# A change to a kernel

A Trainium2 kernel in Tile. Each change is traced through the code before it is run; then its result is given, and at the end why.

## The inputs

The reference program's inputs, by name, type and shape:

~~~text
x: float32 [4, 56, 56, 256]
L0_conv_wq: float32 [256, 256]
L0_conv_bq: float32 [256]
L0_conv_wk: float32 [256, 256]
L0_conv_bk: float32 [256]
L0_conv_wv: float32 [256, 256]
L0_conv_bv: float32 [256]
L0_conv_wo: float32 [256, 256]
L0_conv_bo: float32 [256]
L1_conv_global_feat: float32 [8, 256]
L1_conv_pos: float32 [8, 1024, 3]
L1_conv_W_adj: float32 [256, 256]
L1_conv_W_aff: float32 [256, 256]
L1_conv_b_aff: float32 [256]
L1_conv_ln_gamma: float32 [256]
L1_conv_ln_beta: float32 [256]
L2_conv_w_qkv: float32 [256, 768]
L2_conv_b_qkv: float32 [768]
L2_conv_w_proj: float32 [256, 256]
L2_conv_b_proj: float32 [256]
L2_conv_rpb0: float32 [4, 13, 13]
L2_conv_rpb1: float32 [4, 13, 13]
L3_conv_qkv_weight: float32 [768, 256]
L3_conv_qkv_bias: float32 [768]
L3_conv_proj_weight: float32 [256, 256]
L3_conv_proj_bias: float32 [256]
L3_conv_rel_bias_table: float32 [169, 8]
L3_conv_rel_index: int32 [2401]
~~~

## The kernel

This version passes the check below. Parts that the changes do not touch are left out, as marked.

~~~python
from contextlib import ExitStack
import numpy as np
import concourse.bass as bass
import concourse.tile as tile
from concourse import mybir
from concourse._compat import with_exitstack
from concourse.masks import make_identity
FP = mybir.dt.float32
I32 = mybir.dt.int32
AF = mybir.ActivationFunctionType
ALU = mybir.AluOpType
AX = mybir.AxisListType
# ... lines 13 to 15 left out
T = S * S
C = 256
P = 128
CC = C // P
# ... lines 20 to 22 left out
NCH = 7
CH = T // NCH
# ... lines 25 to 52 left out
    at = 0
# ... lines 54 to 68 left out
    out, at = {}, 0
# ... lines 70 to 78 left out
    out, at = {}, 0
# ... lines 80 to 99 left out
    for (a, b), (y0, (x0, x1), (r0, nr), (c0, n), nk, second, at) in types.items():
# ... lines 101 to 141 left out
def fused_blocks(ctx: ExitStack, tc: tile.TileContext, d: dict):
    nc = tc.nc
    out = d["out"]
    const = ctx.enter_context(tc.tile_pool(name="const", bufs=1))
# ... lines 146 to 173 left out
    bv0, bv2, bv3, baff, gamma, beta = (bc[:, i, :] for i in range(6))
# ... lines 175 to 197 left out
    with tc.tile_pool(name="setup", bufs=1) as sp:
        def toeplitz(dst, src, n, rows_q, first, mask):
# ... lines 200 to 205 left out
            for h in range(4):
# ... lines 207 to 211 left out
                step = 512 // n
                for k in range(0, nk, step):
# ... lines 214 to 217 left out
                    mv = mk.rearrange("p (k c) -> p k c", c=n)
                    mv = mv.to_broadcast([QT, kk, n]) if mv.shape[1] == 1 else mv[:, k:k + kk, :]
# ... lines 220 to 258 left out
    def group_stats(pool):
        st = pool.tile([P, CC, NCH, 6], FP, name="gn_st")
        mv = pool.tile([P, CC, 2], FP, name="gn_mv")
# ... lines 262 to 267 left out
        pm = ps_m()
# ... lines 269 to 278 left out
    def normalise(dst, src, gst, h):
        nc.vector.tensor_scalar(dst, src, gst[:, h, 0:1], gst[:, h, 1:2], ALU.subtract, ALU.mult)
    def project(w, col, rhs, n):
        pm = ps_m()
# ... lines 283 to 307 left out
            at = pool.tile([KP, 4 * QT], FP, tag="at", name="at", bufs=3)
# ... lines 309 to 338 left out
    def layer0():
        with tc.tile_pool(name="l0", bufs=1) as big, tc.tile_pool(name="l0w", bufs=2) as pool:
# ... lines 341 to 349 left out
                xn = pool.tile([P, CC, 8, PAD], FP, tag="xn", name="xn0")
# ... lines 351 to 371 left out
                xn = pool.tile([P, CC, 8 * PAD], FP, tag="xn", name="xnq0")
# ... lines 373 to 393 left out
    def layer1():
        with tc.tile_pool(name="l1", bufs=1) as big, tc.tile_pool(name="l1w", bufs=2) as pool:
# ... lines 396 to 398 left out
            for c in range(NCH):
                cols = slice(c * CH, (c + 1) * CH)
                x1 = pool.tile([P, CC, CH], FP, tag="x1", name="x1")
                sq = pool.tile([P, CC, CH], FP, tag="sq", name="sq", bufs=1)
# ... lines 403 to 421 left out
            for t in range(NT):
# ... lines 423 to 447 left out
                    at = pool.tile([QT, 4 * QT], FP, tag="at", name="at1", bufs=3)
# ... lines 449 to 465 left out
                mv = pool.tile([QT, 2], FP, tag="mv", name="mv1")
# ... lines 467 to 469 left out
                rstd = pool.tile([QT, 1], FP, tag="rstd", name="rstd")
                nc.gpsimd.tensor_tensor(rstd, mv[:, 1:2], mhalf[:QT, 0:1], ALU.pow)
                nc.vector.tensor_scalar(y, y, mv[:, 0:1], rstd, ALU.subtract, ALU.mult)
                nc.gpsimd.tensor_tensor(y, y, gamma[:QT], ALU.mult)
                nc.gpsimd.tensor_tensor(y, y, beta[:QT], ALU.add)
                nc.vector.scalar_tensor_tensor(y, y, 0.01, y, ALU.mult, ALU.max)
# ... lines 476 to 482 left out
    def layer2():
        with tc.tile_pool(name="l2", bufs=1) as big, tc.tile_pool(name="l2w", bufs=2) as pool:
# ... lines 485 to 494 left out
            for c in range(NCH):
                n = min(10, S - 8 * c)
                xn = pool.tile([P, CC, 10 * S], FP, tag="xn", name="xn2")
                for h in range(CC):
                    normalise(xn[:, h, :n * S], xT[:, h, 8 * c * S:(8 * c + n) * S], gst, h)
# ... lines 500 to 506 left out
                for t0 in range(0, len(tiles), 4):
                    pm = ps_m()
                    sizes = []
                    for j, (slot, r, nr) in enumerate(tiles[t0:t0 + 4]):
# ... lines 511 to 513 left out
                        sizes.append(nr * S)
# ... lines 515 to 522 left out
                for slot, r0, nr in sets:
                    xp = pool.tile([P, CC, 2, 2, 4 * G2], FP, tag="xp", name="xp2", bufs=1)
                    for h in range(CC):
                        for a in range(2):
                            src = xT[:, h, r0 * S:(r0 + 2 * nr) * S].rearrange("p (i a j b) -> p a b i j", a=2, b=2, j=G2)
                            normalise(xp[:, h, a, :, :nr * G2].rearrange("p b (i j) -> p b i j", j=G2), src[:, a], gst, h)
# ... lines 529 to 537 left out
            for g in range(NCH):
                xn = pool.tile([P, CC, 10 * S], FP, tag="xn", name="xnq2")
# ... lines 540 to 542 left out
                for h in range(CC):
                    normalise(xn[:, h, :CH], xT[:, h, g * CH:(g + 1) * CH], gst, h)
# ... lines 545 to 549 left out
                for i in range(4):
# ... lines 551 to 554 left out
                    elif t >= NT - 2:
# ... lines 556 to 561 left out
                    a, b = divmod(i, 2)
# ... lines 563 to 565 left out
                    elif g == NCH - 1:
# ... lines 567 to 573 left out
                    for head in range(0, 4, 2):
                        mk = m1 if nr1 == 8 else m1e[:, :, e1:e1 + 7, :]
                        attend(pool, 8 * S, head, (
# ... lines 577 to 579 left out
                            [(u * QT, n, lambda h, slot=slot, n=n: v1[:n, slot, h * HD:(h + 1) * HD])
                             for u, (slot, n) in enumerate(vt1)],
                        ), po, sums)
                    for head in range(4, 8, 2):
                        attend(pool, 8 * S, head, (
# ... lines 585 to 587 left out
                            [(u * QT, n, lambda h, slot=slot, n=n: v2[:n, a, b, slot, (h - 4) * HD:(h - 3) * HD])
                             for u, (slot, n) in enumerate(vt2)],
# ... lines 590 to 598 left out
    def layer3(store_rows):
        with tc.tile_pool(name="l3", bufs=1) as big, tc.tile_pool(name="l3w", bufs=2) as pool:
            gst = group_stats(big)
            for wr in range(8):
# ... lines 603 to 610 left out
                xn = pool.tile([P, CC, WC], FP, tag="xn", name="xn3")
                for h in range(CC):
                    for w, x in pieces(xn[:, h, :].rearrange("p (w i j) -> p w i j", i=7, j=7), h):
                        normalise(w, x, gst, h)
# ... lines 615 to 635 left out
                for head in range(0, NH, 2):
# ... lines 637 to 652 left out
                    nc.gpsimd.tensor_tensor(lg, lg, mx.to_broadcast([98, 2, 4, 98]), ALU.subtract)
# ... lines 654 to 660 left out
                        at = pool.tile([98, WC], FP, tag="at", name="at3", bufs=3)
# ... lines 662 to 676 left out
                for _, n, r0 in rows:
                    store_rows(r0, n)
    for b in range(NIMG):
# ... lines 680 to 685 left out
        layer1()
# ... lines 687 to 689 left out
def direct_blocks(ctx: ExitStack, tc: tile.TileContext, d: dict, watch):
    nc = tc.nc
    const = ctx.enter_context(tc.tile_pool(name="dconst", bufs=1))
    dram = ctx.enter_context(tc.tile_pool(name="ddram", bufs=1, space=bass.MemoryType.DRAM))
    ps = None
    no_step = lambda: None
    stream_of = [[d["x"][b] for b in range(NIMG)]]
    stream_of += [[dram.tile([C, T], FP, name=f"x{l}_{b}") for b in range(NIMG)] for l in range(1, 4)]
# ... lines 698 to 706 left out
    bv0, bv2, bv3, baff, gamma, beta = (bc[:, i, :] for i in range(6))
# ... lines 708 to 717 left out
    def psum_tile(tag, bufs, banks=1):
        shape = [P, 512] if banks == 1 else [P, banks, 512]
        return ps.tile(shape, FP, tag=tag, name="ps_" + tag, bufs=bufs)
# ... lines 721 to 727 left out
    parts_of = [NCH, NB0, NCH, 2 * NSB]
    raw = [[const.tile([P, CC, n, 6], FP, name=f"st{l}_{b}") for b in range(NIMG)] for l, n in enumerate(parts_of)]
    stats, pending = {}, []
    seen_parts = {}
    def add_stats(l, b, i, x):
        if l < 4:
# ... lines 734 to 736 left out
            if seen_parts[l, b] == parts_of[l]:
                pending.extend(group_stats(l, b))
    def group_stats(l, b):
        st = raw[l][b]
        mv = const.tile([P, CC, 2], FP, name=f"mv{l}_{b}")
        gst = const.tile([P, CC, 2], FP, name=f"gst{l}_{b}")
        dv = const.tile([P, CC], FP, name=f"dv{l}_{b}")
        def channels():
            for h in range(CC):
                nc.vector.bn_aggr(out=mv[:, h, :], in_=st[:, h].rearrange("p a b -> p (a b)"))
        def mean():
            pm = ps_m()
            nc.tensor.matmul(pm[:, :CC], lhsT=group, rhs=mv[:, :, 0], start=True, stop=True)
            nc.vector.tensor_copy(gst[:, :, 0], pm[:, :CC])
            nc.vector.tensor_tensor(dv, mv[:, :, 0], gst[:, :, 0], ALU.subtract)
            nc.vector.tensor_tensor(dv, dv, dv, ALU.mult)
            nc.vector.tensor_tensor(dv, dv, mv[:, :, 1], ALU.add)
# ... lines 754 to 762 left out
    def step_stats():
        if pending:
            pending.pop(0)()
    def known(l, b):
        while (l, b) not in stats:
            pending.pop(0)()
        return stats[l, b]
    def normalise(dst, src, gst, h):
        nc.vector.tensor_scalar(dst, src, gst[:, h, 0:1], gst[:, h, 1:2], ALU.subtract, ALU.mult)
    def project(w, col, rhs, n):
        pm = ps_m()
# ... lines 774 to 783 left out
        pm = ps_m()
# ... lines 785 to 793 left out
    def value_tiles(v, a, c, n, xn, w, bias, dst):
        t0, t1 = c * n // P, (c + 1) * n // P if (c + 1) * n < T else -(-T // P)
        pm = ps_m()
        sizes = [min(P, T - t * P) for t in range(t0, t1)]
        mine = sizes[2 * a:2 * a + 2]
        for j, k in enumerate(mine):
# ... lines 800 to 803 left out
        for k in sorted(set(mine)):
            js = [j for j, kj in enumerate(mine) if kj == k]
# ... lines 806 to 819 left out
    def attend_quads(pool, units):
        def logits(w):
# ... lines 822 to 824 left out
            for u, (k, q, *_) in enumerate(w["pieces"]):
# ... lines 826 to 833 left out
            nc.gpsimd.tensor_tensor(ev[1], ev[1], w["emask"].to_broadcast([nk, 2, nu * nq]), ALU.mult)
        def products(w):
            nk, nq = w["nk"], w["nq"]
            for k in range(2):
                for u, (_, _, v, start, stop) in enumerate(w["pieces"]):
# ... lines 839 to 843 left out
        held, done = None, no_step
        for w in units:
            logits(w)
            done()
            w["fill"]()
            if held:
                products(held)
                done = held["done"]
            held = w
        done()
        products(held)
        held["done"]()
    def attend_pairs(pool, units):
        def logits(w):
# ... lines 858 to 861 left out
            for i, (k, q, _) in enumerate(w["quads"]):
# ... lines 863 to 866 left out
            for a in range(2):
# ... lines 868 to 873 left out
                else:
                    nc.scalar.activation(ev, sv, AF.Exp)
                    nc.gpsimd.tensor_tensor(parts(ev), parts(ev), w["emask"], ALU.mult)
                w["e"].append(e)
# ... lines 878 to 884 left out
        def products(w):
            nk, nq = w["nk"], w["nq"]
            for k in range(2):
                for i, (_, _, v) in enumerate(w["quads"]):
# ... lines 889 to 895 left out
        held = None
        for w in units:
            logits(w)
            if held:
                both(held)
            w["fill"]()
            if held:
                products(held)
                held["done"]()
            held = w
        both(held)
        products(held)
        held["done"]()
    def spread(units, steps):
        n = len(units)
        for i, w in enumerate(units):
            mine = steps[i * len(steps) // n:(i + 1) * len(steps) // n]
            w["fill"] = lambda mine=mine: [f() for f in mine]
            yield w
    def lazily(make, i, n):
        made = []
        return [lambda k=k: (made or made.extend(make(i)), made[k]()) for k in range(n)]
    hr = lambda j: slice(j * HD, (j + 1) * HD)
    def layer0(early, big, pool, brief):
        types, width = tile_types()
        xs, looks = {}, {}
        def load(r, held=xs, tag="x"):
            b, g = divmod(r, NCH)
            held[r] = brief.tile([P, CC, CH], FP, tag=tag, name="x0", bufs=3 if tag == "x" else 4)
            nc.sync.dma_start(out=held[r], in_=tokens_of(0, b, g * CH, CH))
        def first_look(r):
            add_stats(0, *divmod(r, NCH), looks.pop(r))
        q = {(0, i): brief.tile([P, CC, BT], FP, tag="q", name="q0", bufs=6) for i in range(3)}
        for r in (3, 4, 5, 6, 0, 1, 2):
            load(r, *(() if r < 3 else (looks, "xs")))
# ... lines 931 to 934 left out
        known(0, 0)
# ... lines 936 to 947 left out
        def prepare(r):
            c = r % NCH
            xn = xns[r] = brief.tile([P, CC, CH + P // 2], FP, tag="xn", name="xn0")
            x = xs.pop(r)
            at = left(c, CH)
            for h in range(CC):
                normalise(xn[:, h, at:at + CH], x[:, h, :], known(0, r // NCH), h)
# ... lines 955 to 958 left out
            if 3 < r + 2 < NIMG * NCH:
                load(r + 2)
        def project_rows(r):
            b, g = divmod(r, NCH)
            xn = xns.pop(r)
            at = left(g, CH)
            v = brief.tile([P, 4, C], FP, tag="v", name="v0", bufs=1)
            def values(a):
                value_tiles(v, a, g, CH, xn, wv, bv0, vd[b])
# ... lines 968 to 974 left out
            def queries(m):
                pm = project(wq, m * P, lambda h: xn[:, h, at:at + CH], CH)
                y = 8 * g
                while y < 8 * (g + 1):
# ... lines 979 to 985 left out
            return [lambda f=f, m=m: f(m) for f in (values, keys, queries) for m in range(2)]
        def pair(r, t):
            b, g = divmod(r, NB0)
            ty = (tile_type(g, NB0), tile_type(t, NTC))
            (r0, _), (x0, x1) = key_range(TR * g, TR * (g + 1)), COLS[t:t + 2]
            _, _, (_, nr), _, nk, second, at = types[ty]
            c0, n = key_range(x0, x1)
            nq = TR * (x1 - x0)
            kk = (kE if t in (0, NTC - 1) else kI)[:, :, t // 2].rearrange("p q r c -> p q (r c)")
            qq = q[b, g].rearrange("p q (r c) -> p q r c", c=S)[:, :, :, x0:x1]
            box = {}
            def gather():
                box["o"] = psum_tile("o", 2)
                box["v"] = pool.tile([P, 2, C], FP, tag="vp", name="vp0", bufs=3)
                src = vd[b][:, :]
                for u, k0 in enumerate((0, second)):
                    for p, y, x, rows, cols in row_runs(k0, nk, n):
                        nc.sync.dma_start(out=box["v"][p:p + rows * cols, u, :], in_=bass.AP(
                            src.tensor, src.offset + ((r0 + y) * S + c0 + x) * C, [[S * C, rows], [C, cols], [1, C]]))
            def finish():
                pv = box["o"][:, :4 * nq].rearrange("p (q k c) -> p q k c", q=CC, c=nq)
                rs = pool.tile([P, CC * QT], FP, tag="rs", name="rs0")[:, :CC * nq]
                rv = rs.rearrange("p (q c) -> p q c", q=CC)
                if ty == (1, 1):
                    nc.vector.reciprocal(rv, pv[:, :, 1, :])
                else:
                    nc.vector.tensor_tensor(
                        rv, pv[:, :, 1, :],
                        outside[:, 3 * ty[0] + ty[1]:3 * ty[0] + ty[1] + 1, :nq].to_broadcast([P, CC, nq]), ALU.add)
                    nc.vector.reciprocal(rv, rv)
                seen_by_row(pool, rs, NTC * r + t)
                nc.vector.tensor_tensor(
                    attns[r].rearrange("p q (r c) -> p q r c", c=S)[:, :, :, x0:x1],
                    pv[:, :, 0, :].rearrange("p q (r c) -> p q r c", c=x1 - x0),
                    rs.rearrange("p (q r c) -> p q r c", q=CC, c=x1 - x0), ALU.mult)
            def quad(hq):
# ... lines 1022 to 1024 left out
                return (keys, lambda j: qq[hr(j), hq],
                        lambda j, u: box["v"][:nk, u, (4 * hq + j) * HD:(4 * hq + j + 1) * HD])
            m = [m0t[:nk, a:a + 1, at:at + 2 * nq].rearrange("p (o i) c -> p o i c", o=1).to_broadcast([nk, 2, 2, 2 * nq])
                 for a in range(2)]
            return dict(quads=[quad(0), quad(1)], nk=nk, nq=nq, mask=m[0], emask=m[1], first=gather, done=finish,
                        o=lambda k, i: box["o"][:, (2 * i + k) * nq:(2 * i + k + 1) * nq])
        def project_out(r):
            b, g = divmod(r, NB0)
            x = pool.tile([P, CC, BT], FP, tag="xr", name="xr0")
            nc.sync.dma_start(out=x, in_=tokens_of(0, b, g * BT, BT))
            def step(m):
                pm = project(wo, m * P, lambda h: attns[r][:, h, :], BT)
                nc.vector.scalar_tensor_tensor(x[:, m, :], pm, bo0[:, m:m + 1], x[:, m, :], ALU.add, ALU.add)
                if m:
                    add_stats(1, b, g, x)
                    nc.sync.dma_start(out=tokens_of(1, b, g * BT, BT), in_=x)
            return [lambda m=m: step(m) for m in range(CC)]
        def stream():
            n = NIMG * NCH
            rows = []
            for c in range(2, n):
                rows += lazily(project_rows, c, 6)
                rows.append(lambda c=c: prepare(c + 1) if c + 1 < n else None)
            look_at = {}
            for b in range(NIMG - 1):
                for i in range(NCH):
                    look_at.setdefault(NB0 * b + min(i // 2 + (b == 0), 3), []).append((b + 1) * NCH + i)
            gone = 0
            for r in range(NIMG * NB0):
                b, g = divmod(r, NB0)
                to = min(len(rows), (7 * (7 * r + 12)) // 8)
                steps, gone = rows[gone:to], to
                steps += [lambda i=i: first_look(i) for i in sorted(looks)]
                steps.append(lambda r=r: [load(i, looks, "xs") for i in look_at.get(r + 1, [])])
                for i in range(3 if g > 3 or g == 0 else 0):
                    steps.insert(2 * i, step_stats)
                if r:
                    steps += table[:3]
                    if len(table) in (1, 2, 3):
                        steps.append(tables.close)
                    del table[:3]
                    at = (len(steps) + 1) // 2
                    steps[at:at] = project_out(r - 1)
                attns[r] = pool.tile([P, CC, BT], FP, tag="attn", name="attn0")
                yield from spread([pair(r, t) for t in range(NTC)], steps)
        for r in range(3):
            prepare(r)
            if r == 0:
                load(3)
            if r < 2:
                for step in project_rows(r):
                    step()
# ... lines 1077 to 1081 left out
        for step in project_out(NIMG * NB0 - 1):
            step()
    def layer1(early, big, pool, late, next_layer):
        NB, REST = divmod(T, P)
        NC4 = NB // 4
        nonlocal m_bufs
        m_bufs = 1
        w_aff = weight(early, "waff", C)
        acc = big.tile([P, NB, C + 1], FP, name="acc")
        racc = big.tile([P, C + 1], FP, name="racc")
        xnT = big.tile([P, CC, (NB + 1) * P], FP, name="xnT")
        xw = big.tile([P, NB + 1, C + 1], FP, name="xw")
        xdr = big.tile([P, CC, P], FP, name="xdr")
        offd = big.tile([P, P], FP, name="offd")
        nc.vector.tensor_scalar(offd, ident, -1.0, 1.0, ALU.mult, ALU.add)
        nc.vector.memset(xw[:, :, C:], -1.0)
        def tokens(b, c, ps_a=ps_m):
            tiles = range(4 * c, min(4 * c + 4, NB + 1))
            k, m = P, len(tiles)
# ... lines 1101 to 1119 stand in the diff
                    for h in range(CC):
                        nc.tensor.matmul(pm[:k, i:i + 1], lhsT=sq[:, h, i * P:i * P + k], rhs=ones[:, 0:1],
                                         start=(h == 0), stop=(h == CC - 1))
                nc.vector.tensor_scalar_max(rn[:k, :m, 0], pm[:k, :m], TINY * TINY)
                nc.gpsimd.tensor_tensor(rn[:k, :m, 0], rn[:k, :m, 0], mhalf[:k, 0:1].to_broadcast([k, m]), ALU.pow)
                nc.gpsimd.tensor_tensor(
                    dg[:k, :m, :k], ident[:k, :k].rearrange("p (o q) -> p o q", o=1).to_broadcast([k, m, k]),
                    rn[:k, :m, :].to_broadcast([k, m, k]), ALU.mult)
            def values(i0):
                pm = ps_a()
                mm = min(2, m - i0)
                for i in range(i0, i0 + mm):
                    for h in range(CC):
                        nc.tensor.matmul(pm[:k, (i - i0) * C:(i - i0 + 1) * C], lhsT=box["x"][:, h, i * P:i * P + k],
                                         rhs=w_aff[:, h, :], start=(h == 0), stop=(h == CC - 1))
                evac(i0 // 2, xw[:k, 4 * c + i0:4 * c + i0 + mm, :C],
                     pm[:k, :mm * C].rearrange("p (a b) -> p a b", b=C))
            def unit_length():
                pm = ps_a()
                nc.tensor.matmul(pm[:, :n].rearrange("p (m k) -> p m k", k=k), lhsT=ones[:k, :], rhs=box["dg"][:k, :m, :k],
                                 start=True, stop=True)
                nc.vector.tensor_tensor(xnT[:, :, 4 * c * P:4 * c * P + n], box["x"][:, :, :n],
                                        pm[:, :n].rearrange("p (o k) -> p o k", o=1).to_broadcast([P, CC, n]), ALU.mult)
# ... lines 1143 to 1149 stand in the diff
            xd[j] = pool.tile([P, CC, P], FP, tag="xd", name="xd", bufs=3)
            for h in range(CC):
                nc.gpsimd.tensor_scalar_mul(xd[j][:, h, :], xnT[:, h, j * P:(j + 1) * P], adj[:, h:h + 1])
        def logits(b, j, first, last):
            n = (last - first) * P
            s = psum_tile("s", 2)
            for h in range(CC):
                nc.tensor.matmul(s[:, :n], lhsT=xd[j][:, h, :], rhs=xnT[:, h, first * P:last * P],
                                 start=(h == 0), stop=(h == CC - 1))
            e = pool.tile([P, 512], FP, tag="e", name="e1", bufs=3)
            nc.scalar.activation(e[:, :n], s[:, :n], AF.Exp, scale=5.0)
# ... lines 1161 to 1167 stand in the diff
            else:
                touched.add((b, i))
                copy(acc[:, i, :], pv[:, :C + 1])
        def rest_logits(q):
            s = psum_tile("s", 2)
# ... lines 1173 to 1181 left out
            for h in range(CC):
                nc.tensor.matmul(s[:REST, :REST], lhsT=xdr[:, h, :REST], rhs=xnT[:, h, NB * P:NB * P + REST],
                                 start=(h == 0), stop=(h == CC - 1))
            own = pool.tile([REST, REST], FP, tag="own", name="own", bufs=1)
            nc.scalar.activation(own, s[:REST, :REST], AF.Exp, scale=5.0)
            nc.gpsimd.tensor_tensor(own, own, offd[:REST, :REST], ALU.mult)
            return e, own
        def rest_transposed(e):
            at = pool.tile([P, 512], FP, tag="at", name="at1")
# ... lines 1191 to 1195 left out
        def rest_products(b, q, e, own, at):
            po = psum_tile("o", 2)
            for i in range(4):
                pv = [psum_tile("v", 2) for a in range(2)]
                for a in range(2):
                    half = slice(a * REST, (a + 1) * REST)
                    nc.tensor.matmul(pv[a][:, :C + 1], lhsT=e[half, i * P:(i + 1) * P], rhs=xw[half, NB, :], start=True, stop=True)
                for a in range(2):
                    add_up(b, 8 * q + 4 * a + i, pv[a], (nc.vector.tensor_copy, nc.scalar.copy)[a])
# ... lines 1205 to 1210 stand in the diff
                nc.vector.tensor_copy(racc, po[:, :C + 1])
            else:
                nc.vector.tensor_tensor(racc, racc, po[:, :C + 1], ALU.add)
        def transposed(b, j, first, last, e):
            at = pool.tile([P, 512], FP, tag="at", name="at1")
# ... lines 1216 to 1224 left out
        def products(b, j, first, last, e, at):
# ... lines 1226 to 1229 left out
            def by_row(i):
                nc.tensor.matmul(out[j][:, :C + 1], lhsT=e[:, col(i)] if i == j else at[:, col(i)],
                                 rhs=xw[:, i, :], start=(i == j), stop=(i == NB - 1))
# ... lines 1233 to 1236 left out
            rows = list(range(first, last))
            if first == j:
                by_row(rows.pop(0))
            for n, i in enumerate(others):
# ... lines 1241 to 1256 stand in the diff
            nc.gpsimd.tensor_tensor(u[:n], xw[:n, j, :C], baff[:n], ALU.add)
            if j < NB:
                nc.vector.tensor_tensor(y, out[j][:, :C + 1], acc[:, j, :], ALU.add)
            else:
                nc.vector.tensor_copy(y[:n], racc[n:])
                nc.vector.tensor_tensor(y[:n], y[:n], racc[:n], ALU.add)
            nc.vector.reciprocal(rd[:n], y[:n, C:])
# ... lines 1264 to 1279 stand in the diff
                    nc.tensor.transpose(pt[:, h * n:(h + 1) * n], y[:, h * P:(h + 1) * P], ident[:n, :n])
                pt = pt[:, :CC * n].rearrange("p (h q) -> p h q", h=CC)
                t0 = j * P
                while t0 < j * P + n:
                    c = t0 // CH
                    t1 = min(j * P + n, (c + 1) * CH)
                    x = residual(b, c)
                    xv = x[:, :, t0 - c * CH:t1 - c * CH]
                    nc.vector.tensor_tensor(xv, xv, pt[:, :, t0 - j * P:t1 - j * P], ALU.add)
                    full[b, c] = full.get((b, c), 0) + t1 - t0
                    if full[b, c] == CH:
# ... lines 1291 to 1296 stand in the diff
            if b == 0:
                units += [(b, None, q) for q in range(2)]
            for j in range(NB):
                units += [(b, j, i, min(i + 4, NB)) for i in range(j, NB, 4)]
                if j == 0:
                    units.append((b, None, 2))
                if b + 1 < NIMG and 0 <= j - 20 < 2:
                    units.append((b + 1, None, j - 20))
# ... lines 1305 to 1333 stand in the diff
                for c in (NC4, 2 * w[2], 2 * w[2] + 1):
                    now((w[0], c))
                return rest_logits(w[2])
            now((w[0], (w[3] - 1) // 4))
            return logits(*w)
        e = begin(units[0])
        for k, w in enumerate(units):
            b, j, first = w[:3]
            if first == j:
# ... lines 1343 to 1346 left out
                if (b, j) == (NIMG - 2, 8):
                    small += [(done + 20, step, None) for step in next_layer()]
# ... lines 1349 to 1354 left out
            if j is None:
                rest_products(b, first, *e, at)
                done += 4
                if first == NC4 // 2 - 1:
                    last_add = finish(b, NB)
            else:
# ... lines 1361 to 1369 stand in the diff
        xs = held["xs"] = {}
        def load(i):
            b, c = divmod(i, 2 * NSB)
            xs[i] = early.tile([P, CC, WC2], FP, tag="x", name="x2")
            nc.sync.dma_start(out=xs[i], in_=tokens_of(2, b, c * WC2, WC2))
        held["load"] = load
        load(0)
        held["w"] = weight(early, "wqkv2", 3 * C)
        bias = held["bias"] = early.tile([P, 4, w1 + w2], FP, name="bias2", bufs=1)
        for a in (1, 0):
            nc.sync.dma_start(out=bias[:, 2 * a:2 * a + 2, :], in_=d["bias2"][:, 2 * a:2 * a + 2, :])
        def exponential(h, i):
            part = bias[:, h, i * (w1 + w2) // 3:(i + 1) * (w1 + w2) // 3]
            nc.scalar.activation(part, part, AF.Exp)
        return [lambda h=h, i=i: exponential(h, i) for h in (2, 3) for i in range(3)]
    def layer2(held, big, pool, brief, last_steps):
        nonlocal m_bufs
        m_bufs = 2
        xs, load, w_qkv, bias = (held[n] for n in ("xs", "load", "w", "bias"))
# ... lines 1389 to 1396 left out
        def prepare(i):
            b, c = divmod(i, 2 * NSB)
            x = xs.pop(i)
            if i + 1 < NIMG * 2 * NSB:
                load(i + 1)
            xn = xns[i] = brief.tile([P, CC, 448], FP, tag="xn", name="xn2")
            at = left(c, WC2)
            for h in range(CC):
                normalise(xn[:, h, at:at + WC2], x[:, h, :], known(2, b), h)
# ... lines 1406 to 1409 left out
        def project_rows(i):
            b, c = divmod(i, 2 * NSB)
            xn = xns.pop(i)
# ... lines 1413 to 1417 left out
            def values(a):
                value_tiles(v, a, c, WC2, xn, w_qkv[:, :, 2 * C:], bv2, vd[b])
# ... lines 1420 to 1439 left out
            return [lambda f=f, m=m: f(m) for f in (values, keys, queries) for m in range(2)]
        def pair(r, m, i):
            im, g = divmod(r, NSB)
            box = {}
# ... lines 1444 to 1451 left out
            else:
                n, y, at0 = G2, g, w1
                a, b = divmod(i, 2)
# ... lines 1455 to 1457 left out
            _, ways, (_, nr), nc_, nk, second, at = (types2 if m else types1)[tile_type(y, n // TR), 0 if m else i % 2]
# ... lines 1459 to 1463 left out
            def gather():
                box["o"] = psum_tile("o", 2)
                box["v"] = pool.tile([P, 2, 2, P], FP, tag="vp", name="vp2", bufs=3)
                src = vd[im][:, :]
                for t in range(2):
# ... lines 1469 to 1473 left out
                    for u, k0 in enumerate((0, second)):
                        for p, ky, kx, rows, some in row_runs(k0, nk, nc_):
                            nc.sync.dma_start(out=box["v"][p:p + rows * some, t, u, :], in_=bass.AP(
                                src.tensor, src.offset + v0 + ky * sr + kx * sc, [[sr, rows], [sc, some], [1, P]]))
            def finish():
                pv = box["o"][:, :4 * nq].rearrange("p (t k c) -> p t k c", t=2, c=nq)
                rs = pool.tile([P, 2 * QT], FP, tag="rs", name="rs2")[:, :2 * nq]
                nc.vector.reciprocal(rs.rearrange("p (t c) -> p t c", t=2), pv[:, :, 1, :])
                seen_by_row(pool, rs, NIMG * NB0 * NTC + 8 * r + 4 * m + i)
                dst = view(attns[r])
                if cols[0][1] == cols[1][0]:
                    nc.vector.tensor_tensor(
                        dst[:, :, cols[0][0]:cols[1][1]].rearrange("p r (t c) -> p t r c", t=2),
                        pv[:, :, 0, :].rearrange("p t (r c) -> p t r c", c=nw),
                        rs.rearrange("p (t r c) -> p t r c", t=2, c=nw), ALU.mult)
                else:
                    for t, (x0, x1) in enumerate(cols):
                        nc.vector.tensor_tensor(dst[:, :, x0:x1], pv[:, t, 0, :].rearrange("p (r c) -> p r c", c=nw),
                                                rs[:, t * nq:(t + 1) * nq].rearrange("p (r c) -> p r c", c=nw), ALU.mult)
            def quad(t):
# ... lines 1494 to 1496 left out
                return keys, lambda j: qq[hr(j), :, cols[t][0]:cols[t][1]], lambda j, u: box["v"][:nk, t, u, hr(j)]
# ... lines 1498 to 1500 left out
            return dict(quads=[quad(0), quad(1)], nk=nk, nq=nq, mask=both(0), emask=both(2), first=gather, done=finish,
                        o=lambda k, t: box["o"][:, (2 * t + k) * nq:(2 * t + k + 1) * nq])
        def project_out(r):
            b, g = divmod(r, NSB)
            def step(y, m, box={}):
                c = 2 * g + y
                if m == 0:
                    box["x"] = pool.tile([P, CC, WC2], FP, tag="xr", name="xr2")
                    nc.sync.dma_start(out=box["x"], in_=tokens_of(2, b, c * WC2, WC2))
                x = box["x"]
                pm = project(w_p, m * P, lambda h: attns[r][:, h, y * WC2:(y + 1) * WC2], WC2)
                nc.vector.scalar_tensor_tensor(x[:, m, :], pm, bp2[:, m:m + 1], x[:, m, :], ALU.add, ALU.add)
                if m:
                    add_stats(3, b, c, x)
                    nc.sync.dma_start(out=tokens_of(3, b, c * WC2, WC2), in_=x)
            return [lambda m=m, y=y: step(y, m) for y in range(2) for m in range(CC)]
        def stream():
            n = NIMG * NSB
            for r in range(n):
                attns[r] = pool.tile([P, CC, 2 * WC2], FP, tag="attn", name="attn2")
                work = [[] for _ in range(8)]
                for y, i in enumerate((2 * r + 3, 2 * r + 4)):
                    if i < 2 * n:
                        v0, v1, k0, k1, q0, q1 = lazily(project_rows, i, 6)
                        for a, steps in enumerate(((v0, k0), (v1, q0), (k1,), (q1,))):
                            work[4 * y + a] += steps
                    if i + 1 < 2 * n:
                        work[4 * y + 3].append(lambda i=i: prepare(i + 1))
                if r:
                    for u, step in zip((2, 3, 6, 7), project_out(r - 1)):
                        work[u].append(step)
                for u in (1, 4, 5):
                    work[u].append(step_stats)
                for u, w in enumerate(pair(r, m, i) for i in range(4) for m in range(2)):
                    w["fill"] = lambda steps=work[u]: [f() for f in steps]
                    yield w
        prepare(0)
        for i in range(3):
            prepare(i + 1)
            for step in project_rows(i):
                step()
                if i and last_steps:
                    last_steps.pop(0)()
        for step in last_steps:
            step()
        attend_pairs(pool, stream())
        for step in project_out(NIMG * NSB - 1):
            step()
    m3d = dram.tile([98, 2, NH, 4, 98], FP, name="m3d")
    def table_steps(big, pool):
# ... lines 1551 to 1580 left out
        def mask(ty):
# ... lines 1582 to 1585 left out
            mv = m.rearrange("p (q j) k -> p q j k", j=4)[:, :, 2:4]
            nc.scalar.activation(mv, mv, AF.Exp)
# ... lines 1588 to 1590 left out
    def check_sizes(pool):
        pos = pool.tile([P, d["pos"].shape[1]], FP, name="pos")
        nc.sync.dma_start(out=pos, in_=d["pos"])
        nc.vector.tensor_tensor(pos, pos, pos, ALU.mult)
        nc.vector.tensor_scalar(pos, pos, POS_MAX ** 2, 2 * SUM_MAX, ALU.is_gt, ALU.mult)
        nc.vector.tensor_reduce(watch[1][:, 2 * CC:2 * CC + 1], pos, AX.X, ALU.add)
        nc.vector.tensor_tensor(pos[:, :CC], adj, adj, ALU.mult)
        nc.vector.tensor_scalar(pos[:, :CC], pos[:, :CC], ADJ_MAX ** 2, 2 * SUM_MAX, ALU.is_gt, ALU.mult)
        nc.vector.tensor_reduce(watch[1][:, 2 * CC + 1:], pos[:, :CC], AX.X, ALU.add)
    def layer3(early, big, pool, brief):
        def image_rows(wr):
            return [(0, 7, 7 * wr + 3)] if wr < 7 else [(0, 4, S - 4), (4, 3, 0)]
        def transfer(l, r, x, out):
            b, wr = divmod(r, 8)
# ... lines 1605 to 1608 left out
        def load(r):
            xs[r] = early.tile([P, CC, WC], FP, tag="x", name="x3")
            transfer(3, r, xs[r], 0)
        load(0)
        w_qkv = weight(early, "wqkv3", 3 * C)
# ... lines 1614 to 1622 left out
        def prepare(r):
            x = xs.pop(r)
            if r + 1 < NIMG * 8:
                load(r + 1)
            xn = xns[r] = early.tile([P, CC, WC], FP, tag="xn", name="xn3")
            for h in range(CC):
                for w, xv in parts(xn[:, h, :], x[:, h, :]):
                    normalise(w, xv, known(3, r // 8), h)
        def project_rows(r):
            xn = xns.pop(r)
# ... lines 1633 to 1642 left out
            def values(a):
                value_rows(v, a, 98, xn, w_qkv[:, :, 2 * C:], bv3)
            return [lambda f=f, m=m: f(m) for m in range(2) for f in (keys, queries, values)]
        def quad(r, hq):
            b, wr = divmod(r, 8)
            qT, kT, v = qkv[r]
            box = {}
            def output(k, u):
                if k + u == 0:
                    box["o"] = psum_tile("o", 1, 2)
                return box["o"][:, k, u * 98:(u + 1) * 98]
            def finish():
                rs = pool.tile([P, WC], FP, tag="rs", name="rs3")
                nc.vector.reciprocal(rs, box["o"][:, 1, :WC])
                seen(rs)
                nc.vector.scalar_tensor_tensor(attns[r][:, hq, :], box["o"][:, 0, :WC], 1.0, rs, ALU.mult, ALU.mult,
                                               accum_out=watch[2][:, 2 * r + hq:2 * r + hq + 1])
# ... lines 1660 to 1665 left out
            return dict(pieces=[piece(u) for u in range(4)], nk=98, nq=98, width=WC, mask=mk[:, 0:2, :],
                        emask=mk[:, 2:4, :], sum=watch[2][:98, i:i + 1], o=output, first=no_step, done=finish)
        def project_out(r):
            x = pool.tile([P, CC, WC], FP, tag="xr", name="xr3")
            transfer(3, r, x, 0)
            def step(m):
                pm = project(w_p, m * P, lambda h: attns[r][:, h, :], WC)
                pr = pool.tile([P, WC], FP, tag="pr", name="pr3")
                nc.scalar.activation(pr, pm, AF.Identity, bias=bp3[:, m:m + 1])
                for w, xv in parts(pr, x[:, m, :]):
                    nc.gpsimd.tensor_tensor(xv, xv, w, ALU.add)
                if m:
                    transfer(4, r, x, 1)
            return [lambda m=m: step(m) for m in range(CC)]
        def stream():
            n = NIMG * 8
            for r in range(n):
# ... lines 1683 to 1685 left out
                for hq in range(CC):
                    steps = out[hq:hq + 1] + rows[3 * hq:3 * hq + 3]
                    if hq and r + 2 < n:
                        steps.append(lambda r=r: prepare(r + 2))
                    steps.append(step_stats)
                    w = quad(r, hq)
                    w["fill"] = lambda steps=steps: [f() for f in steps]
# ... lines 1693 to 1695 left out
        for step in project_rows(0):
            step()
        attend_quads(pool, stream())
        for r in range(NIMG * 8 - 2, NIMG * 8):
            for step in project_out(r):
                step()
    E = mybir.EngineType
    def run(l, layer, fixed, kinds):
        nonlocal ps
        with ExitStack() as pools:
            own = [pools.enter_context(pool_of(l, k)) for k in kinds]
            ps = pools.enter_context(tc.tile_pool(name=f"dpsum{l}", bufs=2, space=PSUM, reuse_waits="tile"))
            if fixed:
                pools.enter_context(tc.manual_schedule(engines=fixed))
            return layer(own)
    def pool_of(l, k):
        return tc.tile_pool(name=f"d{l}" + ("e", "", "w", "l")[k], bufs=(2, 1, 2, 2)[k],
                            side="right" if l % 2 else "left", reuse_waits="tile")
    run(0, lambda own: layer0(*own), None, range(4))
# ... lines 1715 to 1721 stand in the diff
    nc = tc.nc
    n = len(watch)
    t = pool.tile([P, n + 2], FP, name="bounds")
    for i, w in enumerate(watch):
        nc.vector.tensor_reduce(t[:, i:i + 1], w, AX.X, ALU.add)
    nc.vector.tensor_tensor(t[:, :n], t[:, :n], t[:, :n], ALU.mult)
# ... lines 1728 to 1734 left out
def _bias2(rpb, n):
    types, width = window_types(n)
    m = np.full((P, 4, width), NEG, np.float32)
    for y1, tiles, (r0, _), nc_, nk, second, at in types.values():
        for x1, x2 in tiles:
            qr, qc = np.divmod(np.arange(TR * (x2 - x1)), x2 - x1)
            y, x, c0 = y1 + qr, x1 + qc, window_range(x1, x2, n)[0]
            y0, x0 = np.clip(y - 3, 0, n - 7), np.clip(x - 3, 0, n - 7)
            for u, k0 in enumerate((0, second)):
                kr, kc = np.divmod(k0 + np.arange(nk), nc_)
                ky, kx = (r0 + kr)[:, None], (c0 + kc)[:, None]
                ok = (ky >= y0) & (ky <= y0 + 6) & (kx >= x0) & (kx <= x0 + 6)
# ... lines 1747 to 1751 left out
def _arrays(i):
# ... lines 1753 to 1763 left out
    b2, b3 = np.asarray(i["L2_conv_b_qkv"]), np.asarray(i["L3_conv_qkv_bias"])
    g["vec"] = f(np.stack([col(v) for v in (
        i["L0_conv_bk"], i["L0_conv_bo"], b2[C:2 * C], i["L2_conv_b_proj"], b3[C:2 * C], i["L3_conv_proj_bias"],
        np.diagonal(np.asarray(i["L1_conv_W_adj"])), i["L0_conv_bq"], b2[:C], b3[:C])], axis=1))
    g["bc"] = f(np.stack([np.asarray(v) for v in (
        i["L0_conv_bv"], b2[2 * C:], b3[2 * C:], i["L1_conv_b_aff"], i["L1_conv_ln_gamma"], i["L1_conv_ln_beta"])]))
# ... lines 1770 to 1804 left out
~~~

## The check

Each version is built for the chip and then run in the instruction-level simulator with its race detector on. The run must end, and the outputs must be finite and agree with the reference within bounds. A version can fail by a data race, a semaphore race, a deadlock, NaN or inf, wrong values, a read of memory that it has not written, or a refusal by the build. The simulator fills memory that was never written with NaN and refuses most reads of bytes that still belong to an earlier tile. Tile gives a tile its slot at its first write; tiles of one tag take their slots in the order in which the code first writes them, while other ready work may be reordered; a deadlock over slots is found when the kernel is built.

## Change 1, to the kernel above

~~~diff
--- before.py
+++ after.py
@@ -1101,19 +1101,19 @@
             n = m * P
             box = {}
             def load():
-                x = early.tile([P, CC, 512], FP, tag="x", name="x1")
+                x = box["x0"] = early.tile([P, CC, 512], FP, tag="x", name="x1")
                 if c < NC4:
                     nc.sync.dma_start(out=x[:, :, :n], in_=tokens_of(1, b, 4 * c * P, n))
                 else:
                     for i in range(2):
                         nc.sync.dma_start(out=x[:, :, i * REST:(i + 1) * REST], in_=tokens_of(1, b, NB * P, REST))
-                x1 = box["x"] = early.tile([P, CC, 512], FP, tag="xn", name="xn1")
-                sq = box["sq"] = x
-                for h in range(CC):
-                    normalise(x1[:, h, :n], x[:, h, :n], known(1, b), h)
-                nc.scalar.activation(sq[:, :, :n], x1[:, :, :n], AF.Square)
+                box["x"] = early.tile([P, CC, 512], FP, tag="xn", name="xn1")
+            def normal(h):
+                normalise(box["x"][:, h, :n], box["x0"][:, h, :n], known(1, b), h)
+                if h:
+                    nc.scalar.activation(box["x0"][:, :, :n], box["x"][:, :, :n], AF.Square)
             def lengths():
-                pm, sq = ps_a(), box["sq"]
+                pm, sq = ps_a(), box["x0"]
                 rn = early.tile([P, 4, 1], FP, tag="rn", name="rn")
                 dg = box["dg"] = early.tile([P, 4, P], FP, tag="dg", name="dg", bufs=1)
                 for i, t in enumerate(tiles):
@@ -1143,7 +1143,7 @@
                 if c == NC4:
                     for h in range(CC):
                         nc.gpsimd.tensor_scalar_mul(xdr[:, h, :], xnT[:, h, NB * P:], adj[:, h:h + 1])
-            return [load, lengths] + [lambda i=i: values(i) for i in range(0, m, 2)] + [unit_length]
+            return [load], [lambda h=h: normal(h) for h in range(CC)], [lengths] + [lambda i=i: values(i) for i in range(0, m, 2)] + [unit_length]
         xd, out, xr = {}, {}, {}
         y_rest = late.tile([REST, C + 1], FP, name="yr", bufs=1)
         def scaled(j):
@@ -1161,7 +1161,24 @@
             if first == j:
                 nc.gpsimd.tensor_tensor(e[:, :P], e[:, :P], offd, ALU.mult)
             return e
-        touched = set()
+        touched, open_tiles = set(), []
+        ticks, due = [], []
+        ticked = 0
+        def settle(tile):
+            while open_tiles and open_tiles[0] <= tile:
+                add = next((a for a in small if a[2] == -1), None)
+                if add:
+                    small.remove(add)
+                    add[1]()
+                else:
+                    due.pop(0)[1]()
+        def tick():
+            nonlocal ticked
+            ticked += 1
+            if due and due[0][0] <= ticked:
+                due.pop(0)[1]()
+            elif ticks:
+                ticks.pop(0)()
         def add_up(b, i, pv, copy=nc.vector.tensor_copy):
             if (b, i) in touched:
                 nc.vector.tensor_tensor(acc[:, i, :], acc[:, i, :], pv[:, :C + 1], ALU.add)
@@ -1205,6 +1222,7 @@
                 for a in range(2):
                     nc.tensor.matmul(po[a * REST:(a + 1) * REST, :C + 1], lhsT=at[:, i * P + a * REST:i * P + (a + 1) * REST],
                                      rhs=xw[:, 8 * q + 4 * a + i, :], start=(i == 0), stop=(i == 3 and (a == 1 or own is None)))
+                tick()
             if own is not None:
                 nc.tensor.matmul(po[:REST, :C + 1], lhsT=own, rhs=xw[:REST, NB, :], start=False, stop=True)
             if q == 0:
@@ -1241,16 +1259,24 @@
                 by_column(i)
                 if n:
                     by_row(rows.pop(0))
+                tick()
             for i in rows:
                 by_row(i)
         full = {}
         def residual(b, c):
             if (b, c) not in xr and c < NCH:
+                if NCH * b + c >= 3:
+                    b3, c3 = divmod(NCH * b + c - 3, NCH)
+                    settle((b3, min(((c3 + 1) * CH - 1) // P, NB - 1)))
                 xr[b, c] = late.tile([P, CC, CH], FP, tag="xr", name="xr1", bufs=3)
                 nc.sync.dma_start(out=xr[b, c], in_=tokens_of(1, b, c * CH, CH))
             return xr.get((b, c))
         def finish(b, j):
             n = P if j < NB else REST
+            if j < NB:
+                if len(open_tiles) > 4:
+                    settle(open_tiles[-5])
+                open_tiles.append((b, j))
             y = late.tile([P, C + 1], FP, tag="y", name="y", bufs=5) if j < NB else y_rest
             u = pool.tile([P, C], FP, tag="u", name="u")
             rd = pool.tile([P, 1], FP, tag="rd", name="rd")
@@ -1264,16 +1290,20 @@
             y = y[:n, :C]
             nc.vector.scalar_tensor_tensor(y, y, rd[:n], u[:n], ALU.mult, ALU.add)
             st = pool.tile([P, 6], FP, tag="st", name="st1")
-            mv = pool.tile([P, 2], FP, tag="mv", name="mv1")
+            mv = pool.tile([P, 2], FP, tag="mv", name="mv1", bufs=7)
             nc.vector.bn_stats(out=st[:n], in_=y)
             nc.vector.bn_aggr(out=mv[:n], in_=st[:n])
             nc.vector.tensor_scalar_add(mv[:n, 1:2], mv[:n, 1:2], LN_EPS)
-            rstd = pool.tile([P, 1], FP, tag="rstd", name="rstd")
+            rstd = pool.tile([P, 1], FP, tag="rstd", name="rstd", bufs=7)
             nc.gpsimd.tensor_tensor(rstd[:n], mv[:n, 1:2], mhalf[:n, 0:1], ALU.pow)
-            nc.vector.tensor_scalar(y, y, mv[:n, 0:1], rstd[:n], ALU.subtract, ALU.mult)
-            nc.gpsimd.tensor_tensor(y, y, gamma[:n], ALU.mult)
-            nc.gpsimd.tensor_tensor(y, y, beta[:n], ALU.add)
-            nc.vector.scalar_tensor_tensor(y, y, 0.01, y, ALU.mult, ALU.max)
+            def normal():
+                nc.vector.tensor_scalar(y, y, mv[:n, 0:1], rstd[:n], ALU.subtract, ALU.mult)
+                nc.gpsimd.tensor_tensor(y, y, gamma[:n], ALU.mult)
+                nc.gpsimd.tensor_tensor(y, y, beta[:n], ALU.add)
+            def leaky():
+                nc.vector.scalar_tensor_tensor(y, y, 0.01, y, ALU.mult, ALU.max)
+                if j < NB:
+                    small.append((done + 3, add, -1))
             def add():
                 pt = ps_m()
                 for h in range(CC):
@@ -1291,6 +1321,12 @@
                         add_stats(2, b, c, x)
                         nc.sync.dma_start(out=tokens_of(2, b, c * CH, CH), in_=x)
                     t0 = t1
+                if j < NB:
+                    open_tiles.remove((b, j))
+                if j == NB - 1:
+                    last_add()
+            due.extend([(ticked + 2, normal), (ticked + 5, leaky)])
+            due.sort(key=lambda a: a[0])
             return add
         units = []
         for b in range(NIMG):
@@ -1305,29 +1341,39 @@
         turn = iter(range(6 * (NC4 + 1)))
         fresh = [tokens(0, c, lambda: psum_tile(*(("v", 2), ("o", 2), ("t", 1), ("s", 2))[next(turn) % 4])) for c in range(NC4 + 1)]
         for c in range(2):
-            fresh[c].pop(0)()
+            fresh[c][0].pop()()
         for c in range(NC4 + 1):
-            for step in fresh[c]:
+            for step in fresh[c][1] + fresh[c][2]:
                 step()
             if c + 2 <= NC4:
-                fresh[c + 2].pop(0)()
+                fresh[c + 2][0].pop()()
         small, done = [], 0
+        normals = {}
+        def ready(chunk):
+            for step in normals.pop(chunk, []):
+                if step in ticks:
+                    ticks.remove(step)
+                    step()
         def small_step():
-            for i, (when, step, _) in enumerate(small):
+            for i, (when, step, chunk) in enumerate(small):
                 if when <= done:
                     small.pop(i)
+                    if chunk and chunk != -1:
+                        ready(chunk)
                     return step()
             step_stats()
         def now(chunk):
+            ready(chunk)
             for item in [a for a in small if a[2] == chunk]:
                 small.remove(item)
                 item[1]()
         def replace(b, c):
             if b < NIMG:
-                for item in [a[2] for a in small if a[2]]:
+                for item in [a[2] for a in small if a[2] not in (None, -1)]:
                     now(item)
-                load, *steps = tokens(b, c)
+                (load,), normals[b, c], steps = tokens(b, c)
                 load()
+                ticks.extend([no_step] * 4 + normals[b, c])
                 small[:0] = [(done + 8, step, (b, c)) for step in steps]
         def begin(w):
             if w[1] is None:
@@ -1361,9 +1407,10 @@
                 products(*w, e, at)
                 done += w[3] - first
                 if w[3] == NB:
-                    adds = [finish(b, j)] + ([last_add] if j == NB - 1 else [])
-                    small += [(done + 6, add, None) for add in adds]
+                    finish(b, j)
             e = ahead
+        while ticks or due:
+            tick()
         return [step for _, step, _ in small]
     (types1, w1), (types2, w2) = window_types(S), window_types(G2)
     def layer2_ahead(early, held):
@@ -1715,7 +1762,7 @@
     with pool_of(2, 0) as early, ExitStack() as ends:
         late = ends.enter_context(pool_of(1, 3))
         held = {}
-        last_steps = run(1, lambda own: layer1(*own, late, lambda: layer2_ahead(early, held)), {E.PE}, range(3))
+        last_steps = run(1, lambda own: layer1(*own, late, lambda: layer2_ahead(early, held)), {E.PE, E.DVE}, range(3))
         run(2, lambda own: layer2(held, *own, last_steps), None, range(1, 4))
     run(3, lambda own: layer3(*own), {E.PE, E.DVE, E.Activation, E.Pool}, range(4))
 def unsafe(tc, pool, watch, flag):
~~~

### Trace

1. The diff, hunk by hunk.
- H1: `load` keeps the DMA into tag "x" (now `box["x0"]`) and only declares tag "xn"; normalise and Square move to `normal(h)`; `lengths` reads `box["x0"]`.
- H2: `tokens` returns three lists: load, normals, the rest.
- H3: new `open_tiles`, `ticks`, `due`, `settle`, `tick`.
- H4, H5: `tick()` in `rest_products` (PSUM `po`) and `products` (`out[j]`); `settle` before tags "xr" (bufs=3) and "y" (bufs=5).
- H6: "mv", "rstd" get bufs=7; the tail of `finish` becomes `normal` and `leaky`; `leaky` queues `add` with mark -1.
- H7: `add` removes from `open_tiles` and calls `last_add()` for j = NB-1; `due` gets `normal` at +2, `leaky` at +5.
- H8: prologue order, `ready`, `replace` fills `ticks`.
- H9: `finish` no longer queues adds; drain loop at the end.
- H10: the manual schedule of layer 1 gains `E.DVE`.

2. Constants. NCH = 7 and `8 * c * S` chunks give S = 56, T = 3136, CH = 448; `divmod(T, P)` gives NB = 24, REST = 64, NC4 = 6. `range(4*6, min(28, 25))` gives m = 1, n = 128 = 2·REST, which matches the two DMAs. NIMG is left out.

3. H1, who writes before the first read? `normal(0)` reads x0[:,0] and writes xn[:,0]; `normal(1)` writes xn[:,1], then Square overwrites both halves of x0. Square follows both reads in code order. After the prologue, `lengths`, `values`, `unit_length` run through `small_step` or `now`, both of which call `ready(chunk)` first; `ready` runs each normal still in `ticks`. A chunk is a non-empty tuple, so `chunk and chunk != -1` is true. The lambdas are distinct objects, so `ticks.remove(step)` removes the right one. The order 0, 1 holds in either path.

4. Prologue with DVE in program order; "x" and "xn" have bufs=2. Order: load 0, load 1, normals 0, lengths 0, values, unit_length 0, load 2. Load 2 needs the slot of x(0), last read by the `lengths` matmuls already emitted. xn(2) is first written in `normal(0)` of c=2, after `unit_length` of 0 and 1. No instruction waits on a later one here. `turn` is consumed by 4·6+3 = 27 of 42 calls, unchanged.

5. `replace`. It first flushes every chunk item by `now`, which includes `ready`, so chunk k is fully emitted before load k+1. x and xn of k-1 are long released. Marks None and -1 are skipped; left-over `no_step` entries only delay, and `ready` covers the delay.

6. Tag "y", 5 slots. Before y(j), `settle(open_tiles[-5])` runs when more than 4 are open, and loops until that tile's `add` has been emitted. So at most 4 older y tiles lack a final reader when the fifth is first written. The new tile is appended after the settle. Could `due.pop(0)` hit an empty list? An open tile has either its `leaky` in `due` or its `add` in `small`, except while its own `add` is running, which step 8 takes up.

7. Tags "mv", "rstd", 7 slots, last read in `normal`. Pending normals belong to at most 5 open tiles plus one rest tile: 6 ≤ 7. Tail run: j=20 has one unit (20..24) with at most 3 ticks, j=21 two, j=22 one, j=23 none; the lines defining `others` are left out. Backlog grows there but stays under the cap of step 6. "u", "rd", "st" are consumed inside `finish`. Added space is 5 slots of 8 B and 4 B tiles, small even padded.

8. Tag "xr", 3 slots, and re-entry: `add` calls `residual`, which calls `settle`. For c=3 the target is ((1·448)-1)//128 = 3; chunk 3 starts at token 1344, tile 10. For c=6: target 1791//128 = 13, first tile 21. For (b+1, 0): index 7, target (b, 2239//128 = 17). For (b+1, 2): target (b, min(24, 23)) = (b, 23), whose `add` calls `last_add` and fills chunk 6. The running tile is always above the target, so `open_tiles[0] <= tile` is false for it and the loop cannot wait on itself. The prefetch calls of `residual` (1343–1346) are left out; with a lookahead short enough that `finish` of the target tile has run, settle emits the completing `add` and its store before the new DMA. Adds enter `small` by `append` in leaky order and `next(...)` takes the first, so they run in tile order.

9. `last_add` binding. It is read when `add` of (b, 23) runs, not when it is defined. `finish(b, NB)` runs at unit (b, None, 2), just after j=0 of image b. Could add(b, 23) run after `finish(b+1, NB)` rebinds it? Between them lie the six units of (b+1, 0), about 23 ticks and 24 of `done`. Backlog: at most 10 `due` entries, one per tick, so leaky(b, 23) is out by about tick 10, with `add` due at done+3, inside the next unit. Pending adds number at most 5. The places that call `small_step` are left out, and `small[:0]` puts chunk steps ahead, so this margin cannot be counted exactly. The passing schedule queued the same adds at done+6, with `last_add` as one more item; here settle for (b+1, c) can also force them. A late add would run the wrong image's `last_add` after `y_rest` was overwritten. The printed counts favour an add in time.

10. `y_rest`: normal and leaky of `finish(b, NB)` go out within about 5 ticks, twenty tiles before `last_add`. Leaky with j = NB queues nothing, and (b, NB) never enters `open_tiles`.

11. The end. `while ticks or due: tick()` increments `ticked` on each trip, so `due` drains; the leakies append the last adds to `small` before the return. Those run in layer 2's prologue: `ps_m()` takes layer 2's PSUM pool as before, y and xr live in `late`, while mv and rstd of the closing pool are already read. `prepare(0..3)` needs `known(2, 0)`, complete for NIMG > 1. Chunk (last, 6) triggers its settle with target 13, already closed.

12. `tick` inside open accumulation groups. `normal`, `leaky` and `normal(h)` emit no matmul unless `known(1, b)` pops pending statistics; `ps_m` is a separate tile, hence another bank. The Trainium skill, "PSUM — Partial Sum Buffer", states that `first_mm` clears bits only in the bank of its output, so `po` and `out[j]` are unaffected. `acc` and `racc` are read in the eager part of `finish`, not deferred.

13. H10. With PE and DVE both in code order, a cycle needs an instruction waiting on a later one. Data edges point backward in code; slot edges for x, xn, y, mv, rstd and xr were shown backward in steps 4–8. PSUM tags "o", "v", "s", "t" keep their allocation order; with PE fixed, `out[j]` is read in `finish` directly after `products`, and the left-out lines 1216–1236 are not assessed. All moved instructions keep their engines and SBUF operands.

14. Weighing. No certain fault appears. Possible ones, ranked: a slot deadlock under the DVE manual schedule through left-out code, then the late binding of `last_add`. The riskiest new access is the first write of y(j) on a fixed DVE, closed by `settle(open_tiles[-5])`. The forecast is a pass.

Verdict before the run: it passes the check (chance of passing: 70 in 100).

### Result

The version passed the check. It also gave the right result on a Trainium2 chip.

## Why change 1 passed

A near version deadlocked:

~~~text
DeadlockException: Deadlock detected!
Tile mv1_22965 (needed by I-22967, InstBNStatsAggregate from kernel.py::1295) is waiting for a slot of tag 'mv' of pool 'd1w' (bufs=2); all of that tag's slots are held by mv1_22911, mv1_22948.
Tile xn2_23060 (needed by I-23063, InstTensorCopy from kernel.py::1455) is waiting for a slot of tag 'xn' of pool 'd2l' (bufs=2); all of that tag's slots are held by xn2_23015, xn2_23020.
Tile x2_23127 (needed by I-23128, InstDMACopy from kernel.py::1421) is waiting for a slot of tag 'x' of pool 'd2e' (bufs=2); all of that tag's slots are held by x2_23018, x2_23058.
[cut]
~~~

From that version to this one:

~~~diff
--- before.py
+++ after.py
@@ -1291,9 +1291,9 @@
             nc.vector.scalar_tensor_tensor(y, y, rd[:n], u[:n], ALU.mult, ALU.add)
             st = pool.tile([P, 6], FP, tag="st", name="st1")
-            mv = pool.tile([P, 2], FP, tag="mv", name="mv1")
+            mv = pool.tile([P, 2], FP, tag="mv", name="mv1", bufs=7)
             nc.vector.bn_stats(out=st[:n], in_=y)
             nc.vector.bn_aggr(out=mv[:n], in_=st[:n])
             nc.vector.tensor_scalar_add(mv[:n, 1:2], mv[:n, 1:2], LN_EPS)
-            rstd = pool.tile([P, 1], FP, tag="rstd", name="rstd")
+            rstd = pool.tile([P, 1], FP, tag="rstd", name="rstd", bufs=7)
             nc.gpsimd.tensor_tensor(rstd[:n], mv[:n, 1:2], mhalf[:n, 0:1], ALU.pow)
             def normal():
~~~

The weakest place was the tag "mv". The change moves its last reader, `nc.vector.tensor_scalar(y, y, mv[:n, 0:1], rstd[:n], ...)`, into `normal`, which is emitted only when `due` is popped, while `{E.PE, E.DVE}` keeps VectorE in code order. The last units of an image are short, so consecutive `finish` calls likely come with few ticks between them, and several "mv" tiles await `normal` at once. With bufs=2 the third `bn_aggr` needs a slot that only a later VectorE instruction frees. The near version's message shows this: mv1_22965, needed by I-22967 (InstBNStatsAggregate), waits while mv1_22911 and mv1_22948 hold both slots. The waits on 'xn' and 'x' in layer 2 are likely downstream.

The rule comes from the code and the message: where a tag's writer and last reader are on one engine held in code order, the tag needs a slot for every tile written before the oldest one's last reader is emitted. `settle(open_tiles[-5])` leaves at most 4 older tiles open; with the new tile and the rest tile, which never enters `open_tiles`, that is at most 6, under `bufs=7`. "rstd" has the same deferred reader, but its writer is on `nc.gpsimd`, which is not held in code order; `bufs=2` for it alone is not run. Tile found the cycle while building, so no program existed.

The trace in hindsight. Step 7 decided it: "6 ≤ 7" is the count the near version breaks.

Steps 7, 8, 9 and 13 rested on left-out lines. The pass settles the slot doubt of step 13 and the `last_add` doubt of step 9 for these sizes.

To carry over. When a tile's last reader is deferred into a queue and its engine is held in code order, count how many tiles of that tag can be written before the oldest reader is emitted, at the shortest units of the loop, and compare with `bufs`.
